# A change to a kernel

A Trainium2 kernel in raw Bass. Each change is traced through the code before it is run; then its result is given, and at the end why.

## The inputs

From the reference program:

~~~python
kernel_name = 'mk_gnn_preln_d1_gnn_r8_93fdd7'
_drawn_inputs = setup_inputs
def setup_inputs(seed: int=0):
    np.random.seed(seed)
    _w = jnp.asarray
    def _rec_inputs():
        import jax
        import jax.numpy as jnp
        _gk = jax.random.key(seed)
        x = -0.000202 + 1 * jax.random.normal(jax.random.fold_in(_gk, 1), (6250, 128), jnp.float32)
        _s = jax.random.randint(jax.random.fold_in(_gk, 2), (100000,), 0, 6250, jnp.int32)
        _d = jax.random.randint(jax.random.fold_in(_gk, 3), (100000,), 0, 6250, jnp.int32)
        _loop = jnp.arange(6250, dtype=jnp.int32)
        src = jnp.concatenate([_s, _d, _loop])
        dst = jnp.concatenate([_d, _s, _loop])
        _o = jnp.argsort(dst, stable=True)
        src = src[_o]
        dst = dst[_o]
        edge_type_3 = jax.random.randint(jax.random.fold_in(_gk, 12), (206250,), 0, 3, jnp.int32)
        node_type_3 = jax.random.randint(jax.random.fold_in(_gk, 13), (6250,), 0, 3, jnp.int32)
        return (x, src, dst, edge_type_3, node_type_3)
    x, src, dst, edge_type_3, node_type_3 = _rec_inputs()
    def _L0_gnn_setup():
        import jax, jax.numpy as jnp
        import numpy as np
        N_NODES = 6250
        N_EDGES = 100000
        D = 128
        T = 3
        NODE_IN = D + T * D
        key = jax.random.key(seed)
        ks = jax.random.split(key, 8)
        scale = 0.05
        return {'node_feature': jax.random.normal(ks[0], (N_NODES, D), jnp.float32), 'W_e': jax.random.normal(ks[1], (T, D, D), jnp.float32) * scale, 'b_e': jnp.zeros((T, D), jnp.float32), 'W_n': jax.random.normal(ks[2], (T, D, NODE_IN), jnp.float32) * scale, 'b_n': jnp.zeros((T, D), jnp.float32), 'edge_src': jax.random.randint(ks[3], (N_EDGES,), 0, N_NODES, jnp.int32), 'edge_dst': jax.random.randint(ks[4], (N_EDGES,), 0, N_NODES, jnp.int32), 'edge_type': jax.random.randint(ks[5], (N_EDGES,), 0, T, jnp.int32), 'node_type': jax.random.randint(ks[6], (N_NODES,), 0, T, jnp.int32)}
    _L0_gnn_all = _L0_gnn_setup()
    _L0_gnn_in = {k: v for k, v in _L0_gnn_all.items() if k in ('W_e', 'b_e', 'W_n', 'b_n')}
    del _L0_gnn_all
    return {'x': x, 'src': src, 'dst': dst, 'edge_type_3': edge_type_3, 'node_type_3': node_type_3, 'L0_gnn_W_e': _L0_gnn_in['W_e'], 'L0_gnn_b_e': _L0_gnn_in['b_e'], 'L0_gnn_W_n': _L0_gnn_in['W_n'], 'L0_gnn_b_n': _L0_gnn_in['b_n']}
def setup_inputs(seed=0):
    import zlib
    import numpy as np
    out = dict(_drawn_inputs(seed))
    spreads = {'L0_gnn_b_e': (0.0, 0.1), 'L0_gnn_b_n': (0.0, 0.1)}
    factors = {}
    for name, (base, spread) in spreads.items():
        noise = np.random.default_rng([zlib.crc32(name.encode()), seed]).standard_normal(out[name].shape)
        drawn = base * np.exp(spread * noise) if base else spread * noise
        out[name] = jnp.asarray(drawn.astype(out[name].dtype))
    for name, factor in factors.items():
        out[name] = (out[name] * factor).astype(out[name].dtype)
    return out
~~~

## The kernel

This version passes the check below. Parts that the changes do not touch are left out, as marked.

~~~python
import concourse.bass as bass
from concourse import mybir
from contextlib import ExitStack
F32 = mybir.dt.float32
I32 = mybir.dt.int32
BF16 = mybir.dt.bfloat16
F16 = mybir.dt.float16
ALU = mybir.AluOpType
ACT = mybir.ActivationFunctionType
AX_X = mybir.AxisListType.X
P = 128
T = 3
EPS = 1e-5
TPG = 4
GE = TPG * P
UN = 4
HN = 8
MN = 8
CHUNKS = (8, 24)
XB = 4
DEVIATE = (6, 18)
FAR = 1 << 20
PAD_SRC = 2666666
PAD_TYPE = -T * PAD_SRC
BATCHES = 22
BW = 2
WT = 15
WE = WT * P
LEAD = 4
SLOTS = 6
OFF = (0, 3, 9, 11)
WID = (8, 8, 7, 9)
WS = 9
MID = 9
WG = 20
D_OFF = (0, 4, 8, 12, 16, 20, 24, 29, 32, 35, 39, 43, 47, 51, 55)
D_WID = (9, 9, 8, 8, 8, 7, 7, 6, 7, 8, 8, 8, 8, 8, 9)
D_WS = 9
D_MID = 29
D_AT = 7
SL = 64
CUT = (0, 10, 20, 29, 39, 47, 55, 64)
UNITS = ((0, 1), (2, 3), (4, 5, 6))
OWN = ((0, 1, 2, 3), (5, 6, 7, 8), (10, 11, 12, 13, 14))
CROSS = (4, 9)
BG = BW * len(UNITS)
HALF = 64
LEFT = 32
HB = 49
HOTS = 3
WIDE = 8
WAKE = 10
MC = 7
SLOPE = 15.5
SLACK = 64
AHEAD = 72
def build(nc, x, src, dst, etype, ntype, w_e, b_e, w_n, b_n, out):
    N, D = x.shape
    E = src.shape[0]
    NB = -(-N // P)
    NF = N // P
    NR = N - NF * P
    NR16 = NR // 16 * 16
    G = -(-E // GE)
    GF = E // GE
    ER = E - GF * GE
    TD = T * D
    NW = BATCHES * BW
    E0 = E - NW * WE
    LR = LEAD + NW
    GD = -(-E0 // GE)
    NS = GD
    SF = E0 // GE
    SR = E0 - SF * GE
    PIECES = len(CUT) - 1
    NQ = T * BATCHES
    NA = LEFT + NB * P + SL
    NP = D // P + T
    SB_ = 2
    GB = SB_ + 1
    ES = SB_ * GE
    WC = (WT + 1) // 2
    EW = ES + WC * P
    JT = HB * D_WS
    COUNT = (P, GD - P)
    assert D == P and NR and ER and GF == G - 1 and NB == MC * 7 and NB == HB
    assert SF == GD - 1 and SR and LR <= HALF and LR % 16 == 0 and BW * SL <= 128 and max(D_WID) == D_WS and WT % 2 == 1
    assert HB * max(z - a for a, z in zip(CUT, CUT[1:])) <= 512 and CUT[-1] == SL
    assert 5 * EW <= T * NA and EW % 4 == 0 and OFF[-1] + WS == WG and D_OFF[-1] + D_WS == SL and T * JT < 2048
    assert LEFT >= D_MID and SLOPE * G * 1.0 <= N and P < GD <= 2 * P
    table = nc.dram_tensor("message_table", [NB * P, TD], F32, kind="Internal").ap()
    table_rows = table.rearrange("n (t d) -> (n t) d", t=T)
    kept_planes = nc.dram_tensor("kept_planes", [(T - 1) * MC, P, MC * 3 * D], BF16, kind="Internal").ap()
    own_hT = nc.dram_tensor("own_hT", [NB, D, P], F32, kind="Internal").ap()
    D0, D1 = 1, NS - 7
    def group_at(s):
        return NS - 1 - s
    DENSE = [("build", k) for k in range(BG)]
# ... lines 99 to 103 left out
    EARLY = BG
    SIZE = {"prod": 3, "finish": 9}
    BUILD_SIZE = (2, 2, 3)
    def size(piece):
        kind, i = piece
        return BUILD_SIZE[i % 3] if kind == "build" else SIZE[kind]
# ... lines 110 to 113 left out
        hand, at, room = {}, EARLY, 0.0
# ... lines 115 to 122 left out
    def touches(g, i):
        return SLOPE * g - SLACK - MID <= (i + 1) * P - 1 and SLOPE * g + AHEAD + WG > i * P
    def wide_touches(w, i):
        first = SLOPE / TPG * (E0 // P + w * WT)
        return first - SLACK - D_MID <= (i + 1) * P - 1 and first + AHEAD + SL > i * P
    def plan(hand):
        at = {i: s for s in range(D0, D1 + 1) for kind, i in hand[s] if kind == "prod"}
# ... lines 130 to 140 left out
    HAND = dealt([])
    for _ in range(6):
        HAND = dealt([f + 1 for f in plan(HAND)[4]])
    PROD_STEP, LAST, READY, ORDER, FIN = plan(HAND)
    def pieces(s):
        return HAND.get(s, [])
    LATE = [j for j in range(NB) if FIN[j] > LAST[NQ - 2] + 2]
    SECOND = LATE[1::2]
    def bank_last(j):
        return max([k for k in range(j) if (k in SECOND) == (j in SECOND)], default=None)
    STEPS = FIN[-1] + 3
    ADD_S, ADD_D, THROUGH = [], [], []
# ... lines 153 to 162 left out
    def sums_of(s):
        return [q for q in range(NQ) if LAST[q] + 1 == s]
    def turns_of(s):
        return [q for q in range(NQ) if LAST[q] + 1 == s]
    def adds_of(s):
        return [q for q in range(NQ) if LAST[q] + 2 == s]
    def fin_at(s):
        return [j for j in range(NB) if FIN[j] == s]
    SPLIT = (-1, -1, -1, 0, 0, 0, 2)
    def splits_at(s):
        return [m for m in range(MC) if SPLIT[m] == s]
    def kept_step(k):
        t, c = divmod(k, MC)
        a, z = (PROD_STEP[t * BATCHES * MC] if t else SPLIT[-1]) + 5, PROD_STEP[((t + 1) * BATCHES - 2) * MC]
        return a + (z - 6 - a) * c // (MC - 1)
    KEEP = [kept_step(k) for k in range((T - 1) * MC)]
    FETCH = [PROD_STEP[((k // MC + 1) * BATCHES - 1) * MC + k % MC] for k in range((T - 1) * MC)]
    def keeps_at(s):
        return [k for k in range((T - 1) * MC) if KEEP[k] == s]
    def fetches_at(s):
        return [k for k in range((T - 1) * MC) if FETCH[k] == s]
    with ExitStack() as ctx:
        def sb(name, shape, dt=F32):
            return ctx.enter_context(nc.sbuf_tensor(name, shape, dt))
        def sem(name):
            return ctx.enter_context(nc.semaphore(name))
# ... lines 189 to 194 left out
        def prep(a, k):
            return a[:, k * EW:(k + 1) * EW]
        def near(a):
            return a[:, 0:ES].rearrange("p (b j) -> p b j", b=SB_)
        def far(a):
            return a[:, ES:EW]
        e_src, e_dst, e_typ = (prep(flat, k).bitcast(I32) for k in range(3))
        e_rel, e_ok = (prep(flat, k) for k in (3, 4))
        e_idx = rows[:, 0:SB_, :, :].rearrange("p s u d -> p s (u d)")
        e_key = prep(mem, 0)
        FW = EW - ES
# ... lines 206 to 208 left out
        AB = HB * BW * SL
        KEPT = [u for own in OWN for u in own]
        JW = HB * sum(D_WID[u] for u in KEPT)
        JAT = {u: HB * sum(D_WID[v] for v in KEPT if v < u) for u in KEPT}
        JB = max(AB, NB * D)
        arena = sb("arena", [P, JB + -(-JW // 2)])
        counts = [arena[:, a * AB // 2:(a + 1) * AB // 2].bitcast(F16).rearrange("p (h c) -> p h c", h=HB)
                  for a in range(2)]
        jhot = arena[:, JB:].bitcast(BF16)
        xb = arena[:, 0:NB * D]
        wn_raw = arena[:, NB * D:NB * D + T * NP * D].rearrange("p (t i) -> p t i", t=T)
        lhot = sb("lhot", [P, len(KEPT), P], BF16)
        jmid = {u: sb(f"jmid{u}", [P, 2, HB * D_WID[u]], BF16) for u in CROSS}
        lmid = {u: sb(f"lmid{u}", [P, 2, P], BF16) for u in CROSS}
        onehot = sb("onehot", [P, 4, TPG, T * WS])
        iota_c = sb("iota_c", [P, 1])
        iota_j = sb("iota_j", [P, HB * D_WS], F16)
        iota_l = sb("iota_l", [P, P], F16)
        ident = sb("ident", [P, P])
        lo = sb("lo", [P, GB])
        mid = sb("mid", [P, GB])
        bound = sb("bound", [P, GB])
        all_ok = sb("all_ok", [P, 1])
        rest_row = sb("rest_row", [1, 1])
        idx = sb("idx", [P, NS, TPG], I32)
        key = sb("key", [P, GD, TPG], F16)
        jkey = sb("jkey", [P, NW, 2 * WC])
        lkey = sb("lkey", [P, NW, 2 * WC])
        col_s = sb("col_s", [1, -(-GD // 4) * 4], I32)
        col_d = sb("col_d", [1, BATCHES, 4], I32)
        flag = sb("flag", [1, 4], I32)
        we_raw = spare[:, 0:TD].rearrange("p (t i) -> p t i", t=T)
        bias = [spare[0:3, (1 + k) * TD:(2 + k) * TD] for k in range(2)]
        bias_p = spare[0:3, 3 * TD:5 * TD].rearrange("t (k o) -> t k o", k=2)
        bias_h = spare[0:3, 5 * TD:6 * TD].bitcast(BF16).rearrange("t (k o) -> t k o", k=2)
        nt_raw = spare[:, 7 * TD:7 * TD + P].bitcast(I32)
        nt_f = spare[:, 7 * TD + P:7 * TD + 2 * P]
        iota_p = spare[:, 7 * TD + 2 * P:7 * TD + 3 * P]
        e_aux = spare[:, 7 * TD + 3 * P:7 * TD + 5 * P].bitcast(I32)
        off_v = spare[:, 7 * TD + 5 * P:7 * TD + 5 * P + WC]
        upper = spare[:, 7 * TD + 5 * P + 2 * WC:7 * TD + 5 * P + 2 * WC + 1]
        wid_v = spare[:, 7 * TD + 5 * P + WC:7 * TD + 5 * P + 2 * WC]
        weT = sb("weT", [P, TD])
        wnT = sb("wnT", [P, NP, TD])
        be_all = sb("be_all", [P, TD], BF16)
        bn_all = sb("bn_all", [P, TD], BF16)
        ones = sb("ones", [P, P], BF16)
        pick = sb("pick", [3, 2])
        ntT = sb("ntT", [P, NB])
        mask = sb("mask", [P, T, NB])
        stats = sb("stats", [P, 4, 6])
        mv = sb("mv", [P, NB, 2])
        std = sb("std", [P, NB])
        rstd = sb("rstd", [P, NB])
        nbias = sb("nbias", [P, NB])
        eps = sb("eps", [P, 1])
        zero = sb("zero", [P, 1])
        warm = sb("warm", [P, 1])
        work = sb("work", [P, 3 * MC * D + 4 * D])
        msg = work[:, 0:4 * TD].rearrange("p (s t) -> p s t", s=4)
        more = rows[:, SB_:SLOTS, :, :].rearrange("p s u d -> p (s u d)")
        def msg_at(i):
            s = i % MN
            return msg[:, s, :] if s < UN else more[:, (s - UN) * TD:(s - UN + 1) * TD]
        h = work[:, 4 * TD:4 * TD + 4 * D].rearrange("p (s d) -> p s d", s=4)
        hT = work[:, 4 * TD + 4 * D:4 * TD + 12 * D].rearrange("p (s d) -> p s d", s=HN)
        st = [work[:, a * MC * D:(a + 1) * MC * D].rearrange("p (h d) -> p h d", h=MC) for a in range(3)]
        raw = st[0]
        made = work[:, MC * D:MC * D + MC * 3 * D // 2].bitcast(BF16).rearrange("p (h v d) -> p h v d", h=MC, v=3)
        hT_own = work[:, 3 * MC * D:3 * MC * D + 4 * D].rearrange("p (s d) -> p s d", s=4)
        fb_h_own = work[:, 0:D]
        fb_hT_own = work[:, D:2 * D]
        xr = sb("xr", [P, 4, D])
        slots = sb("slots", [BW * SL, 2, D])
        ps = [ctx.enter_context(nc.psum_tensor(f"ps{i}", [P, 512], F32)) for i in range(8)]
        psT = ps[0:2]
        psH = [ps[2], ps[3], ps[6], ps[7]]
        psE = ps[4:6]
        psS = ps[0]
        psI = ps[1]
        psB = ps[2:5]
        psQ = ps[5:7]
        psF = ps[7]
        def sums_bank(j):
            return psQ[(NQ - 2) % 2] if j in SECOND else psF
        edges_in = sem("edges_in")
        x_in = [sem(f"x_in{i}") for i in range(3)]
        we_in = sem("we_in")
        wn_in = sem("wn_in")
        bias_in = sem("bias_in")
        small_in = sem("small_in")
        zeroed = sem("zeroed")
        consts = sem("consts")
        windows = sem("windows")
        ident_ok = sem("ident_ok")
        types_ok = sem("types_ok")
        bias_ok = sem("bias_ok")
        pads = sem("pads")
        xpad = sem("xpad")
        dv = sem("dv")
        w_t = sem("w_t")
        w_c = sem("w_c")
        stat = sem("stat")
        var_ok = sem("var_ok")
        std_ok = sem("std_ok")
        norm_ok = sem("norm_ok")
        idx_ok = sem("idx_ok")
        key_ok = sem("key_ok")
        jkey_ok = sem("jkey_ok")
        low_ok = sem("low_ok")
        turn_t = sem("turn_t")
        turn_a = sem("turn_a")
        turn_d = sem("turn_d")
        ok_all = sem("ok_all")
        edge_done = sem("edge_done")
        ctl_ok = sem("ctl_ok")
        acc_zero = sem("acc_zero")
        h_ok = sem("h_ok")
        h_t = sem("h_t")
        hT_ok = sem("hT_ok")
        tab_mm = sem("tab_mm")
        tab_msg = [sem(f"tab_msg{i}") for i in range(UN)]
        tab_out = [sem(f"tab_out{i}") for i in range(MN)]
        landed = [sem(f"landed{i}") for i in range(SLOTS)]
        hot_ok = sem("hot_ok")
        grp_mm = sem("grp_mm")
        acc_add = sem("acc_add")
        m_in = [sem(f"m_in{i}") for i in range(3)]
        m_top = sem("m_top")
        m_rest = sem("m_rest")
        m_mid = sem("m_mid")
        m_low = sem("m_low")
        k_in = sem("k_in")
        k_top = sem("k_top")
        k_rest = sem("k_rest")
        k_mid = sem("k_mid")
        k_low = sem("k_low")
        k_out = sem("k_out")
        plane_in = [sem(f"plane_in{c}") for c in range(MC)]
        dhot_ok = sem("dhot_ok")
        d_build = sem("d_build")
        d_count = sem("d_count")
        d_prod = sem("d_prod")
        d_sum = sem("d_sum")
        d_turn = sem("d_turn")
        x_ld = [sem(f"x_ld{i}") for i in range(4)]
        o_st = [sem(f"o_st{i}") for i in range(4)]
        hT_out = [sem(f"hT_out{i}") for i in range(HN)]
        hT_ld = [sem(f"hT_ld{i}") for i in range(4)]
        fin_mm = sem("fin_mm")
        fin_part = sem("fin_part")
        fin_ok = sem("fin_ok")
        fb_free = sem("fb_free")
        fb_in = sem("fb_in")
        fb_go = sem("fb_go")
        fb_land = sem("fb_land")
        fb_hot = sem("fb_hot")
        fb_mm = sem("fb_mm")
        fb_add = sem("fb_add")
        fb_iota = sem("fb_iota")
        fb_zero = sem("fb_zero")
        fb_x = sem("fb_x")
        fb_h = sem("fb_h")
        fb_t = sem("fb_t")
        fb_hT = sem("fb_hT")
        fb_fin = sem("fb_fin")
        fb_part = sem("fb_part")
        fb_row = sem("fb_row")
        fb_out = sem("fb_out")
        fb_iw = arena[:, 0:TD]
        fb_one = arena[:, TD:TD + TPG * TD].rearrange("p (u w) -> p u w", u=TPG)
        fb_key = [arena[:, 5 * TD + k * TPG:5 * TD + (k + 1) * TPG] for k in range(2)]
        fb_raw = arena[:, 5 * TD + 4 * TPG:5 * TD + 7 * TPG].bitcast(I32).rearrange("p (a u) -> p a u", a=3)
        fb_idx = arena[:, 5 * TD + 3 * TPG:5 * TD + 4 * TPG].bitcast(I32)
        fb_stage = arena[:, 6 * TD:7 * TD].rearrange("p (t d) -> p t d", t=T)
        ROWS_OUT = [16 * len(range(s, NB, MN)) for s in range(MN)]
        SETS = "AAAAAADDDADADDA"
        IDX, LOW, KEY, PAIR, OK, TYP = 4, 6, 7, 9, 13, 14
        TURN_AT = (22, 24, 26, 28, 30, 32, 34, 36, 41, 42, 44, 45, 46)
        SHARED = 35
        ZEROES = -(-(T * NA - 5 * EW) // GE)
        EDGE_LOADS = 3 * 6 + 2
        G16 = (SF - P) // 16 * 16
        CUTS = (0,) + CHUNKS + (NB,)
        X_PARTS = -(-(NF - CHUNKS[1]) // XB)
        def blk(i):
            return slice(i * D, (i + 1) * D)
        def act_has(i):
            return i % 2 == 0 or i < SHARED
        def wide_keys(to, m):
            n = 2 * TPG
            b = (m - PAIR) // 2
            return (to[:, :, b * n:(b + 1) * n].rearrange("p w (c h) -> p c h w", h=2),
                    psE[m % 2][:, :].rearrange("p (c h w) -> p c h w", h=2, w=HALF)[:, :, :, LEAD:LR])
        def bank_of(i, p):
            return i // 3 * PIECES + p
        def set_sem(m):
            e = SETS[m]
            return turn_a if e == "A" else turn_d, SETS[:m + 1].count(e)
        block = ctx.enter_context(nc.Block())
        @block.sync
        def _(sp):
            def load_x_rows(a, b, c):
                sp.dma_start(xb[:, a * D:b * D],
                             x[a * P:b * P, :].rearrange("(b p) d -> p b d", p=P)).then_inc(x_in[c], 16)
            arrays = ((e_src, src), (e_typ, etype), (e_dst, dst))
            def first_groups(to, e0):
                sp.dma_start(near(to)[0:P, 0, :], e0[0:P * GE]
                             .rearrange("(r j) -> r j", j=GE)).then_inc(edges_in, 16)
            def more_groups(to, e0):
                sp.dma_start(near(to)[0:G16, 1, :], e0[P * GE:(P + G16) * GE]
                             .rearrange("(r j) -> r j", j=GE)).then_inc(edges_in, 16)
            def last_groups(to, e0):
                sp.dma_start(near(to)[G16:SF - P, 1, :], e0[(P + G16) * GE:SF * GE]
                             .rearrange("(r j) -> r j", j=GE)).then_inc(edges_in, 16)
                sp.dma_start(near(to)[SF - P:GD - P, 1, 0:SR], e0[SF * GE:E0]
                             .rearrange("(r j) -> r j", r=1)).then_inc(edges_in, 16)
            def dense_tiles(e0):
                return e0[E0 - LEAD * WE:E].rearrange("(w u j) -> w u j", u=WT, j=P)
            def dense_rows(to, e0):
                here = far(to).rearrange("p (c j) -> p c j", j=P)
                for h in range(2):
                    sp.dma_start(here[h * HALF:h * HALF + LR, 0:WC - h, :],
                                 dense_tiles(e0)[:, h:WT:2, :]).then_inc(edges_in, 16)
            for c in range(2):
                load_x_rows(CUTS[c], CUTS[c + 1], c)
# ... lines 435 to 440 left out
            for h in range(2):
                sp.dma_start(e_aux[h * HALF:h * HALF + LR, :].rearrange("w (a j) -> w a j", a=2),
                             dense_tiles(dst)[:, 0:D_AT + 1:D_AT, :]).then_inc(edges_in, 16)
            for a in arrays:
                last_groups(*a)
            for i in range(NB):
                sp.wait_ge(hT_ok, i + 1)
                sp.dma_start(own_hT[i, :, :], hT[:, i % HN, :]).then_inc(hT_out[i % HN], 16)
                sp.wait_ge(tab_msg[i % UN], i // UN + 1)
                sp.dma_start(table[i * P:(i + 1) * P, :], msg_at(i)).then_inc(tab_out[i % MN], 16)
                if i < X_PARTS:
                    a = CHUNKS[1] + i * XB
                    load_x_rows(a, min(a + XB, NF), 2)
                if i == X_PARTS:
                    sp.wait_ge(xpad, 1)
                    sp.dma_start(xb[0:NR16, NF * D:NB * D], x[NF * P:NF * P + NR16, :]).then_inc(x_in[2], 16)
                    sp.dma_start(xb[NR16:NR, NF * D:NB * D], x[NF * P + NR16:N, :]).then_inc(x_in[2], 16)
            for s in range(HN):
                sp.wait_ge(hT_out[s], 16 * len(range(s, NB, HN)))
            for s in range(MN):
                sp.wait_ge(tab_out[s], ROWS_OUT[s])
            def load_planes(m):
                if m >= 3:
                    sp.wait_ge(m_low, m - 2)
                sp.dma_start(st[m % 3][:, :, :], table[m * MC * P:(m + 1) * MC * P, 0:D]
                             .rearrange("(h p) d -> p h d", p=P)).then_inc(m_in[m % 3], 16)
            def load_raw(k):
                t, c = k // MC + 1, k % MC
                if k == 0:
                    sp.wait_ge(m_low, MC)
                else:
                    sp.wait_ge(k_low, k)
                sp.dma_start(raw[:, :, :], table[c * MC * P:(c + 1) * MC * P, t * D:(t + 1) * D]
                             .rearrange("(h p) d -> p h d", p=P)).then_inc(k_in, 16)
            def keep(k):
                sp.wait_ge(k_low, k + 1)
                sp.dma_start(kept_planes[k, :, :], made.rearrange("p h v d -> p (h v d)")).then_inc(k_out, 16)
            def fetch(k):
                t, c = k // MC + 1, k % MC
                sp.wait_ge(k_out, 16 * (k + 1))
                sp.wait_ge(d_prod, (t * BATCHES - 1) * MC + c + 1)
                sp.dma_start(planes[:, c * MC:(c + 1) * MC, :, :].rearrange("p h v d -> p (h v d)"),
                             kept_planes[k, :, :]).then_inc(plane_in[c], 16)
            def load_x(j):
                i = ORDER[j]
                if j >= 4:
                    sp.wait_ge(o_st[j % 4], 16 * (j // 4))
                n = min(P, N - i * P)
                sp.dma_start(xr[0:n, j % 4, :], x[i * P:i * P + n, :]).then_inc(x_ld[j % 4], 16)
                sp.dma_start(hT_own[:, j % 4, :], own_hT[i, :, :]).then_inc(hT_ld[j % 4], 16)
            def store(j):
                i = ORDER[j]
                sp.wait_ge(fin_ok, j + 1)
                n = min(P, N - i * P)
                sp.dma_start(out[i * P:i * P + n, :], xr[0:n, j % 4, :]).then_inc(o_st[j % 4], 16)
            for m in splits_at(-1):
                load_planes(m)
            for j in range(3):
                load_x(j)
            for m in splits_at(0):
                load_planes(m)
            for s in range(STEPS):
                for m in splits_at(s + 1):
                    load_planes(m)
                for k in keeps_at(s + 1):
                    load_raw(k)
                for k in keeps_at(s - 2):
                    keep(k)
                for j in fin_at(s - 2):
                    store(j)
                    if j + 3 < NB:
                        load_x(j + 3)
                for k in fetches_at(s):
                    fetch(k)
            for a in range(4):
                sp.wait_ge(o_st[a], 16 * len(range(a, NB, 4)))
        @block.gpsimd
        def _(pool):
            pool.iota(iota_p, [[1, P]], base=0, channel_multiplier=0,
                      allow_small_or_imprecise_dtypes=True).then_inc(consts, 1)
            pool.iota(iota_c[:, :], [[0, 1]], base=0, channel_multiplier=1,
                      allow_small_or_imprecise_dtypes=True).then_inc(consts, 1)
            pool.memset(xb[:, NF * D:NB * D], 0.0).then_inc(xpad, 1)
            pool.memset(e_src[:, GE:EW], PAD_SRC).then_inc(pads, 1)
            pool.memset(e_typ[:, GE:EW], PAD_TYPE).then_inc(pads, 1)
            pool.memset(e_aux, FAR)
            pool.memset(e_dst[:, GE:EW], FAR).then_inc(pads, 1)
            pool.iota(bound[:, 0:SB_], [[4 * P, SB_]], base=0, channel_multiplier=4,
                      allow_small_or_imprecise_dtypes=True).then_inc(consts, 1)
            pool.iota(bound[:, SB_:GB], [[0, 1]], base=E0 // P - LEAD * WT, channel_multiplier=WT,
                      allow_small_or_imprecise_dtypes=True).then_inc(consts, 1)
            pool.iota(iota_j[:, :], [[1, HB * D_WS]], base=1, channel_multiplier=0,
                      allow_small_or_imprecise_dtypes=True).then_inc(consts, 1)
            pool.iota(iota_l[:, :], [[1, P]], base=1, channel_multiplier=0,
                      allow_small_or_imprecise_dtypes=True).then_inc(consts, 1)
            for k in range(ZEROES):
                pool.wait_ge(h_ok, CHUNKS[0] + k + 1)
                a = 5 * EW + k * GE
                pool.memset(flat[:, a:min(a + GE, T * NA)], 0.0).then_inc(acc_zero, 1)
            for done, array in enumerate((1, 0, 3, 2, 4)):
                pool.wait_ge(edge_done, done + 1)
                for k in range(4):
                    a = array * EW + k * EW // 4
                    pool.memset(flat[:, a:a + EW // 4], 0.0).then_inc(acc_zero, 1)
            pool.wait_ge(turn_a, IDX + SB_)
            for s in range(MN):
                pool.wait_ge(tab_out[s], ROWS_OUT[s])
            for s in range(NS):
                if s >= SLOTS:
                    pool.wait_ge(grp_mm, s - (SLOTS - 1))
                for u in range(TPG):
                    pool.indirect_dma_start(
                        out=rows[:, s % SLOTS, u, :], out_offset=None, in_=table_rows,
                        in_offset=bass.IndirectOffsetOnAxis(ap=idx[:, group_at(s), u:u + 1], axis=0),
                    ).then_inc(landed[s % SLOTS], 16)
            pool.wait_ge(ctl_ok, 1)
            rest = pool.value_load(flag[0:1, 0:1], min_val=0, max_val=1)
            with pool.If(rest > 0):
                pool.wait_ge(d_prod, NQ * MC)
                pool.wait_ge(grp_mm, NS)
                pool.wait_ge(d_build, NQ * BW * PIECES)
                pool.iota(fb_iw, [[1, TD]], base=1, channel_multiplier=0,
                          allow_small_or_imprecise_dtypes=True).then_inc(fb_iota, 1)
                turns = pool.alloc_register("turns")
                pool.reg_mov(turns, 1)
                with pool.Fori(0, G) as r:
                    pool.wait_ge(fb_go, pool.snap(turns, min_val=1))
                    pool.reg_add(turns, turns, 1)
                    for u in range(TPG):
                        pool.indirect_dma_start(
                            out=rows[:, 0, u, :], out_offset=None, in_=table_rows,
                            in_offset=bass.IndirectOffsetOnAxis(ap=fb_idx[:, u:u + 1], axis=0),
                        ).then_inc(fb_land, 16)
        @block.tensor
        def _(pe):
            n = [0]
            def weight(a):
                if n[0] >= 2:
                    pe.wait_ge(w_c, n[0] - 1)
                pe.transpose(psT[n[0] % 2][:, 0:P], a, ident[:, :]).then_inc(w_t, 1)
                n[0] += 1
            pe.wait_ge(consts, 6)
            for k in range(WAKE):
                pe.matmul(psE[k % 2][:, 0:HB * WIDE], iota_l[:, :], iota_j[:, 0:HB * WIDE], start=True, stop=True)
            pe.wait_ge(ident_ok, 1)
            pe.wait_ge(we_in, 16)
            for t in range(T):
                weight(we_raw[:, t, :])
            def tr(i):
                pe.wait_ge(h_ok, i + 1)
                pe.transpose(psT[i % 2][:, 0:P], h[:, i % UN, :], ident[:, :]).then_inc(h_t, 1)
            def mm(i):
                s = i % UN
                if i >= UN:
                    pe.wait_ge(tab_msg[s], i // UN)
                if i == 0:
                    pe.wait_ge(hT_ok, 1)
                    pe.matmul(psH[s][:, 0:TD], hT[:, i % HN, :], weT[:, :], start=True, stop=False)
                    pe.wait_ge(bias_ok, 1)
                    pe.matmul(psH[s][:, 0:TD], ones[:, :], be_all[:, :], start=False, stop=True).then_inc(tab_mm, 1)
                    return
                pe.matmul(psH[s][:, 0:TD], ones[:, :], be_all[:, :], start=True, stop=False)
                pe.wait_ge(hT_ok, i + 1)
                pe.matmul(psH[s][:, 0:TD], hT[:, i % HN, :], weT[:, :], start=False, stop=True).then_inc(tab_mm, 1)
            def turn(m, n, cols):
                if m >= 2:
                    pe.wait_ge(*set_sem(m - 2))
                for u in range(n):
                    t = pe.transpose(psE[m % 2][:, u * P:(u + 1) * P], cols(u), ident[:, :])
                t.then_inc(turn_t, 1)
            def row(m, n, col):
                pe.wait_ge(*set_sem(m - 2))
                for b in range(n):
                    t = pe.matmul(psE[m % 2][0:1, b * P:(b + 1) * P], col(b), ident[:, :], start=True, stop=True)
                t.then_inc(turn_t, 1)
            def part(u):
                return slice(u * P, (u + 1) * P)
            pe.wait_ge(w_c, n[0])
            tr(0)
            for i in range(NB):
                if i + 1 < NB:
                    tr(i + 1)
                mm(i)
                if i in TURN_AT:
                    m = TURN_AT.index(i)
                    if m < IDX:
# ... lines 627 to 653 left out
            def gathered(s):
                pe.wait_ge(landed[s % SLOTS], 16 * TPG * (s // SLOTS + 1))
                pe.wait_ge(hot_ok, s + 1)
                if s >= 1:
                    pe.wait_ge(acc_add, ADD_S[s - 1])
                to = psS[:, 0:T * WG].rearrange("p (t w) -> p t w", t=T)
                for u in range(TPG):
                    m = pe.matmul(to[:, :, OFF[u]:OFF[u] + WS], rows[:, s % SLOTS, u, :],
                                  onehot[:, s % 4, u, :].rearrange("p (t w) -> p t w", t=T),
                                  start=(u == 0), stop=(u == TPG - 1), skip_group_check=True)
                m.then_inc(grp_mm, 1)
            def hots(i, u):
                if u in CROSS:
                    return lmid[u][:, i // 3 % 2, :], jmid[u][:, i // 3 % 2, :]
                return lhot[:, KEPT.index(u), :], jhot[:, JAT[u]:JAT[u] + HB * D_WID[u]]
# ... lines 669 to 698 left out
            def turn_slots(q):
                pe.wait_ge(d_sum, q + 1)
                pe.transpose(psQ[q % 2][:, 3 * D:3 * D + BW * SL], slots[:, q % 2, :],
                             ident[0:BW * SL, 0:BW * SL]).then_inc(d_turn, 1)
# ... lines 703 to 769 left out
            def weight(o, a):
                act.wait_ge(w_t, n[0] + 1)
                act.copy(o, psT[n[0] % 2][:, 0:a]).then_inc(w_c, 1)
                n[0] += 1
            def deviations(c):
                a, b = CUTS[c], CUTS[c + 1]
                act.wait_ge(var_ok, c + 1)
                act.activation(std[:, a:b], mv[:, a:b, 1], ACT.Sqrt, bias=eps[:, 0:1]).then_inc(std_ok, 1)
            def norm(i):
                act.activation(h[:, i % UN, :], xb[:, blk(i)], ACT.Relu, scale=rstd[:, i:i + 1],
                               bias=nbias[:, i:i + 1]).then_inc(h_ok, 1)
            def copy_t(i):
                act.wait_ge(h_t, i + 1)
                if i >= HN:
                    act.wait_ge(tab_mm, i - HN + 1)
                    act.wait_ge(hT_out[i % HN], 16 * (i // HN))
                act.copy(hT[:, i % HN, :], psT[i % 2][:, 0:P]).then_inc(hT_ok, 1)
            def relu(i):
                act.wait_ge(tab_mm, i + 1)
                if i >= MN:
                    act.wait_ge(tab_out[i % MN], 16 * (i // MN))
                act.activation(msg_at(i), psH[i % UN][:, 0:TD], ACT.Relu).then_inc(tab_msg[i % UN], 1)
            def take(m):
                act.wait_ge(turn_t, m + 1)
                if m < IDX:
                    act.copy(wnT[:, m, :], psE[m % 2][:, 0:TD]).then_inc(turn_a, 1)
                    return
                if m < LOW:
                    b = m - IDX
                    act.copy(idx[:, b * P:b * P + COUNT[b], :].rearrange("p g u -> p u g"),
                             psE[m % 2][:, :].rearrange("p (u g) -> p u g", u=TPG)[:, :, 0:COUNT[b]]).then_inc(turn_a, 1)
                    return
                act.copy(*wide_keys(jkey, m)).then_inc(turn_a, 1)
# ... lines 803 to 824 left out
            def counted(i):
                q, k = divmod(i, BG)
                if k == 0 and q >= 2:
                    act.wait_ge(d_prod, (q - 1) * MC)
                for p in UNITS[i % 3]:
                    m, n = bank_of(i, p), CUT[p + 1] - CUT[p]
                    a = k // 3 * SL + CUT[p]
                    act.wait_ge(d_build, m + 1)
                    act.copy(counts[q % 2][:, :, a:a + n],
                             psB[m % 3][:, 0:HB * n].rearrange("p (w h) -> p h w", w=n)).then_inc(d_count, 1)
            def plane_top(m):
                act.wait_ge(m_in[m % 3], 16 * (m // 3 + 1))
                act.copy(planes[:, m * MC:(m + 1) * MC, 0, :], st[m % 3][:, :, :]).then_inc(m_top, 1)
            def plane_mid(m):
                act.wait_ge(m_rest, m + 1)
                act.copy(planes[:, m * MC:(m + 1) * MC, 1, :], st[m % 3][:, :, :]).then_inc(m_mid, 1)
            def kept_top(k):
                act.wait_ge(k_in, 16 * (k + 1))
                if k == 0:
                    act.wait_ge(m_low, MC)
                else:
                    act.wait_ge(k_out, 16 * k)
                act.copy(made[:, :, 0, :], raw[:, :, :]).then_inc(k_top, 1)
            def kept_mid(k):
                act.wait_ge(k_rest, k + 1)
                act.copy(made[:, :, 1, :], raw[:, :, :]).then_inc(k_mid, 1)
# ... lines 851 to 894 left out
                def again(i, n, at):
                    act.wait_ge(fb_row, i + 1)
                    act.dma_start(xr[0:n, 0, :], x[at, :]).then_inc(fb_x, 16)
                    act.wait_ge(fb_x, i * 16 + 16)
                    act.activation(fb_h_own, xr[:, 0, :], ACT.Relu, scale=rstd[:, bass.ds(i, 1)],
                                   bias=nbias[:, bass.ds(i, 1)]).then_inc(fb_h, 1)
                    act.copy(fb_stage[:, :, :], nodes[:, :, bass.ds(i * P, P)])
                    act.wait_ge(fb_t, i + 1)
                    act.copy(fb_hT_own, psF[:, TD:TD + P]).then_inc(fb_hT, 1)
                    act.wait_ge(fb_row, i + 2)
                    act.dma_start(out[at, :], xr[0:n, 0, :]).then_inc(fb_out, 16)
                    act.wait_ge(fb_out, i * 16 + 16)
# ... lines 907 to 910 left out
        def _(dve):
            c = [0]
            def link(ins):
                c[0] += 1
                ins.then_inc(dv, 1)
                dve.wait_ge(dv, c[0])
# ... lines 917 to 923 left out
            for h in range(2):
                for n in range(WC):
                    u = min(2 * n + h, WT - 1)
                    dve.memset(off_v[h * HALF:(h + 1) * HALF, n:n + 1], float(D_OFF[u]))
                    m = dve.memset(wid_v[h * HALF:(h + 1) * HALF, n:n + 1], float(D_WID[u]))
            m.then_inc(windows, 1)
            dve.memset(bn_all[:, :], 0.0)
            dve.memset(col_s[:, :], 0)
            dve.memset(col_d[:, :, :], 0)
            dve.wait_ge(consts, 2)
            dve.tensor_scalar(ident[:, :], iota_p, iota_c[:, 0:1], None, ALU.is_equal).then_inc(ident_ok, 1)
            for k in range(2):
                link(dve.tensor_scalar(pick[:, k:k + 1], iota_c[0:3, 0:1], float(k + 1), -1.0, ALU.is_ge, ALU.mult))
            dve.wait_ge(consts, 4)
            link(dve.tensor_scalar(upper[:, :], iota_c[:, 0:1], float(HALF), float(WT * HALF), ALU.is_ge, ALU.mult))
            link(dve.tensor_tensor(bound[:, SB_:GB], bound[:, SB_:GB], upper[:, :], ALU.subtract))
            def three_rows(b, to):
                part, top = bias_p, bias_h
                left = bias[b]
                for k in range(2):
                    link(dve.tensor_copy(top[:, k, :], left))
                    link(dve.scalar_tensor_tensor(out=part[:, k, :], in0=top[:, k, :], scalar=pick[:, k:k + 1], in1=left,
                                                  op0=ALU.mult, op1=ALU.add))
                    left = part[:, k, :]
                return dve.tensor_copy(to, left)
            def sums(i):
                dve.bn_stats(stats[:, i % 4, :], xb[:, blk(i)]).then_inc(stat, 1)
            def moments(i):
                dve.wait_ge(stat, i + 1)
                return dve.bn_aggr(mv[:, i, :], stats[:, i % 4, :])
            def chunk_stats(a, b, whole=True):
                sums(a)
                for i in range(a, b):
                    if i + 1 < b:
                        sums(i + 1)
                    m = moments(i)
                if whole:
                    m.then_inc(var_ok, 1)
            def inverses(k):
                a, b = CUTS[k], CUTS[k + 1]
                dve.wait_ge(std_ok, k + 1)
                link(dve.reciprocal(rstd[:, a:b], std[:, a:b]))
                dve.scalar_tensor_tensor(out=nbias[:, a:b], in0=mv[:, a:b, 0], scalar=-1.0, in1=rstd[:, a:b],
                                         op0=ALU.mult, op1=ALU.mult).then_inc(norm_ok, 1)
            def relu(i):
                dve.wait_ge(tab_mm, i + 1)
                if i >= MN:
                    dve.wait_ge(tab_out[i % MN], 16 * (i // MN))
                dve.tensor_scalar(msg_at(i), psH[i % UN][:, 0:TD], 0.0, None, ALU.max).then_inc(tab_msg[i % UN], 1)
            dve.wait_ge(x_in[0], 16)
            chunk_stats(CUTS[0], CUTS[1])
            inverses(0)
            dve.wait_ge(bias_in, 32)
            three_rows(0, be_all[0:3, :]).then_inc(bias_ok, 1)
            dve.wait_ge(x_in[1], 16)
            chunk_stats(CUTS[1], CUTS[2])
            inverses(1)
            dve.wait_ge(x_in[2], 16 * (X_PARTS + 2))
            chunk_stats(CUTS[2], CUTS[3])
            def parts(a, u):
                return near(a)[:, :, u * P:(u + 1) * P]
            def tile(a, u):
                return far(a)[:, u * P:(u + 1) * P]
            def level(a):
                return a[:, 0:SB_].unsqueeze(2)
            dve.wait_ge(edges_in, 16 * EDGE_LOADS)
            dve.wait_ge(consts, 6)
            dve.wait_ge(windows, 1)
            dve.scalar_tensor_tensor(out=e_idx, in0=near(e_src), scalar=float(T), in1=near(e_typ),
                                     op0=ALU.mult, op1=ALU.add).then_inc(idx_ok, 1)
            dve.tensor_reduce(mid[:, 0:SB_], parts(e_dst, 2), AX_X, ALU.min)
            dve.tensor_reduce(mid[:, SB_:GB], e_aux[:, P:2 * P], AX_X, ALU.min)
            dve.tensor_reduce(lo[:, 0:SB_], near(e_dst), AX_X, ALU.min)
            link(dve.tensor_reduce(lo[:, SB_:GB], e_aux[:, 0:P], AX_X, ALU.min))
            inverses(2)
            dve.scalar_tensor_tensor(out=lo[:, 0:SB_], in0=mid[:, 0:SB_], scalar=float(MID), in1=lo[:, 0:SB_],
                                     op0=ALU.subtract, op1=ALU.min)
            link(dve.scalar_tensor_tensor(out=lo[:, SB_:GB], in0=mid[:, SB_:GB], scalar=float(D_MID), in1=lo[:, SB_:GB],
                                          op0=ALU.subtract, op1=ALU.min))
            dve.sem_inc(low_ok, 1)
            link(dve.tensor_scalar(bound[:, :], bound[:, :], SLOPE / 4, float(SLACK), ALU.mult, ALU.subtract))
            link(dve.tensor_tensor(mid[:, :], lo[:, :], bound[:, :], ALU.subtract))
            link(dve.tensor_scalar(mid[:, :], mid[:, :], float(SLACK + AHEAD), float(FAR), ALU.is_gt, ALU.mult))
            link(dve.tensor_tensor(bound[:, :], bound[:, :], mid[:, :], ALU.add))
            for u in range(TPG):
                dve.scalar_tensor_tensor(out=parts(e_rel, u), in0=parts(e_dst, u), scalar=float(OFF[u]),
                                         in1=level(lo).to_broadcast([P, SB_, P]),
                                         op0=ALU.subtract, op1=ALU.subtract)
            for u in range(WC):
                dve.scalar_tensor_tensor(out=tile(e_rel, u), in0=tile(e_dst, u), scalar=off_v[:, u:u + 1],
                                         in1=lo[:, SB_:GB].to_broadcast([P, P]), op0=ALU.subtract, op1=ALU.subtract)
            dve.tensor_tensor(near(e_key), near(e_dst), level(bound).to_broadcast([P, SB_, GE]), ALU.is_ge)
            link(dve.tensor_tensor(far(e_key), far(e_dst), bound[:, SB_:GB].to_broadcast([P, FW]), ALU.is_ge))
            dve.sem_inc(edge_done, 1)
            link(dve.scalar_tensor_tensor(out=e_ok, in0=e_rel, scalar=0.0, in1=e_key, op0=ALU.is_ge, op1=ALU.mult))
            for u in range(TPG):
                dve.scalar_tensor_tensor(out=parts(e_ok, u), in0=parts(e_rel, u), scalar=float(WID[u]),
                                         in1=parts(e_ok, u), op0=ALU.is_lt, op1=ALU.mult)
            for u in range(WC):
                m = dve.scalar_tensor_tensor(out=tile(e_ok, u), in0=tile(e_rel, u), scalar=wid_v[:, u:u + 1],
                                             in1=tile(e_ok, u), op0=ALU.is_lt, op1=ALU.mult)
            link(m)
            link(dve.scalar_tensor_tensor(out=near(e_key), in0=near(e_typ), scalar=float(WS),
                                          in1=near(e_rel), op0=ALU.mult, op1=ALU.add))
            dve.scalar_tensor_tensor(out=near(e_key), in0=near(e_key), scalar=1.0, in1=near(e_ok),
                                     op0=ALU.add, op1=ALU.mult).then_inc(key_ok, 1)
            link(dve.tensor_scalar(e_hi, far(e_src), 7, None, ALU.arith_shift_right))
            dve.scalar_tensor_tensor(out=e_jlo[:, 1, :], in0=e_hi, scalar=-float(P), in1=far(e_src),
                                     op0=ALU.mult, op1=ALU.add)
            link(dve.scalar_tensor_tensor(out=e_jlo[:, 0, :], in0=far(e_typ), scalar=float(JT), in1=e_hi,
                                          op0=ALU.mult, op1=ALU.add))
            dve.sem_inc(edge_done, 1)
            link(dve.scalar_tensor_tensor(out=e_jlo[:, 0, :], in0=far(e_rel), scalar=float(HB), in1=e_jlo[:, 0, :],
                                          op0=ALU.mult, op1=ALU.add))
            dve.sem_inc(edge_done, 1)
            link(dve.scalar_tensor_tensor(out=e_jlo[:, 0, :], in0=e_jlo[:, 0, :], scalar=1.0,
                                          in1=far(e_ok), op0=ALU.add, op1=ALU.mult))
            dve.sem_inc(jkey_ok, 1)
            three_rows(1, bn_all[0:3, :])
            shape = [P, TPG, T * WS]
            iota_n = psI[:, 0:P]
            iota_b = iota_n[:, 0:T * WS].unsqueeze(1).to_broadcast(shape)
            def hot(s):
                if s >= 4:
                    dve.wait_ge(grp_mm, s - 3)
                dve.tensor_tensor(onehot[:, s % 4, :, :], iota_b, key[:, group_at(s), :].unsqueeze(2).to_broadcast(shape),
                                  ALU.is_equal).then_inc(hot_ok, 1)
            def dense_hot(i):
                q, k = divmod(i, BG)
                t, b = divmod(q, BATCHES)
                w, kind = b * BW + k // 3, k % 3
                if i >= 3:
                    dve.wait_ge(d_build, bank_of(i - 3, UNITS[kind][-1]) + 1)
                def column_hot(to, u):
                    dve.tensor_scalar(to, iota_j[:, 0:HB * D_WID[u]], float(t * JT), jkey[:, w, u:u + 1],
                                      ALU.add, ALU.is_equal)
                numbers = iota_l[:, :] if i < 2 else iota_n
                for u in OWN[kind]:
                    column_hot(jhot[:, JAT[u]:JAT[u] + HB * D_WID[u]], u)
                if kind < 2:
                    u = CROSS[kind]
                    column_hot(jmid[u][:, i // 3 % 2, :], u)
                    dve.tensor_tensor(lmid[u][:, i // 3 % 2, :], numbers, lkey[:, w, u:u + 1].to_broadcast([P, P]),
                                      ALU.is_equal)
                u, n = OWN[kind][0], len(OWN[kind])
                at = KEPT.index(u)
                full = [P, n, P]
                dve.tensor_tensor(lhot[:, at:at + n, :], numbers.unsqueeze(1).to_broadcast(full),
                                  lkey[:, w, u:u + n].unsqueeze(2).to_broadcast(full),
                                  ALU.is_equal).then_inc(dhot_ok, 1)
            def taken(m, to, n):
                dve.wait_ge(turn_t, m + 1)
                return to.rearrange("p g u -> p u g"), psE[m % 2][:, :].rearrange("p (u g) -> p u g", u=TPG)[:, :, 0:n]
            def take_low():
                dve.wait_ge(turn_t, LOW + 1)
                got = psE[LOW % 2]
                dve.tensor_scalar(col_s[:, 0:GD], got[0:1, 0:GD], float(LEFT), None, ALU.add)
                dve.tensor_scalar(col_d[:, :, 0:BW], got[0:1, SB_ * P + LEAD:SB_ * P + LR].rearrange("p (b k) -> p b k", k=BW),
                                  float(LEFT), None, ALU.add).then_inc(turn_d, 1)
            def take_key(b):
                dve.tensor_copy(*taken(KEY + b, key[:, b * P:b * P + COUNT[b], :], COUNT[b])).then_inc(turn_d, 1)
            def take_low_bits(b):
                m = PAIR + 2 * b + 1
                dve.wait_ge(turn_t, m + 1)
                to, got = wide_keys(lkey, m)
                dve.tensor_scalar(to, got, 1.0, None, ALU.add).then_inc(turn_d, 1)
            relu(SHARED)
            link(dve.scalar_tensor_tensor(out=e_ok, in0=e_typ, scalar=0.0, in1=e_ok, op0=ALU.is_lt, op1=ALU.max))
            dve.sem_inc(edge_done, 1)
            relu(SHARED + 2)
            link(dve.tensor_reduce(all_ok[:, :], e_ok, AX_X, ALU.min))
            dve.sem_inc(ok_all, 1)
            dve.sem_inc(edge_done, 1)
            relu(SHARED + 4)
            take_low()
            take_key(0)
            relu(SHARED + 6)
            take_key(1)
            dve.wait_ge(turn_a, 1)
            own = wnT[:, 0, :].rearrange("p (t o) -> p t o", t=T)
            dve.tensor_tensor(own, own, ident[:, :].unsqueeze(1).to_broadcast([P, T, D]), ALU.add)
            relu(SHARED + 8)
            take_low_bits(0)
            dve.wait_ge(small_in, 32)
            dve.tensor_copy(nt_f, nt_raw).then_inc(types_ok, 1)
            relu(SHARED + 10)
            dve.wait_ge(turn_a, SETS[:PAIR + 1].count("A"))
            dve.wait_ge(turn_d, SETS[:PAIR + 2].count("D"))
            dense_hot(0)
            relu(SHARED + 12)
            take_low_bits(1)
            dve.wait_ge(turn_a, SETS[:PAIR + 3].count("A"))
            dve.wait_ge(turn_d, SETS[:PAIR + 4].count("D"))
            dense_hot(1)
            assert SHARED + 12 == NB - 2
            dve.wait_ge(turn_t, OK + 1)
            link(dve.tensor_reduce(rest_row[:, :], psE[OK % 2][0:1, 0:P], AX_X, ALU.min))
# ... lines 1121 to 1124 left out
            def at_col(reg, width):
                return bass.ds(dve.snap(reg, min_val=0, max_val=NA - width), width)
            def add_to(there, sums_, count):
                if count > 1:
                    dve.wait_ge(acc_add, count - 1)
                dve.tensor_tensor(there, sums_, there, ALU.add).then_inc(acc_add, 1)
            def add(s):
                g = group_at(s)
                if s == 0 or g % 4 == 3:
                    dve.load(cols, col_s[0:1, g - g % 4:g - g % 4 + 4])
                dve.wait_ge(grp_mm, s + 1)
                add_to(acc[:, :, at_col(cols[g % 4], WG)], psS[:, 0:T * WG].rearrange("p (t w) -> p t w", t=T), ADD_S[s])
            def dense_add(q):
                t, b = divmod(q, BATCHES)
                dve.load(dense_cols, col_d[0:1, b, :])
                dve.wait_ge(d_turn, q + 1)
                for k in range(BW):
                    add_to(acc[:, t, at_col(dense_cols[k], SL)], psQ[q % 2][:, 3 * D + k * SL:3 * D + (k + 1) * SL],
                           ADD_D[q] - BW + k + 1)
            def dense_sum(q):
                dve.wait_ge(d_prod, (q + 1) * MC)
                if q >= 2:
                    dve.wait_ge(d_turn, q - 1)
                dve.tensor_reduce(slots[:, q % 2, :], psQ[q % 2][0:BW * SL, 0:3 * D].rearrange("p (v d) -> p d v", v=3),
                                  AX_X, ALU.add).then_inc(d_sum, 1)
            def plane_rest(m):
                dve.wait_ge(m_top, m + 1)
                dve.tensor_tensor(st[m % 3][:, :, :], st[m % 3][:, :, :], planes[:, m * MC:(m + 1) * MC, 0, :],
                                  ALU.subtract).then_inc(m_rest, 1)
            def plane_low(m):
                dve.wait_ge(m_mid, m + 1)
                dve.tensor_tensor(planes[:, m * MC:(m + 1) * MC, 2, :], st[m % 3][:, :, :],
                                  planes[:, m * MC:(m + 1) * MC, 1, :], ALU.subtract).then_inc(m_low, 1)
            def kept_rest(k):
                dve.wait_ge(k_top, k + 1)
                dve.tensor_tensor(raw[:, :, :], raw[:, :, :], made[:, :, 0, :], ALU.subtract).then_inc(k_rest, 1)
            def kept_low(k):
                dve.wait_ge(k_mid, k + 1)
                dve.tensor_tensor(made[:, :, 2, :], raw[:, :, :], made[:, :, 1, :], ALU.subtract).then_inc(k_low, 1)
            def finish(j):
                i = ORDER[j]
                dve.wait_ge(x_ld[j % 4], 16 * (j // 4 + 1))
                dve.wait_ge(fin_mm, j + 1)
                for t in range(T):
                    if t:
                        dve.wait_ge(fin_part, (T - 1) * j + t)
                    dve.scalar_tensor_tensor(out=xr[:, j % 4, :], in0=sums_bank(j)[:, t * D:(t + 1) * D], scalar=mask[:, t, i:i + 1],
                                             in1=xr[:, j % 4, :], op0=ALU.mult, op1=ALU.add).then_inc(
                                                 fin_part if t < T - 1 else fin_ok, 1)
# ... lines 1174 to 1218 left out
            with dve.If(rest > 0):
# ... lines 1220 to 1249 left out
                dve.memset(fb_raw[:, 0, :], 0)
                dve.memset(fb_raw[:, 1, :], PAD_TYPE)
                dve.memset(fb_raw[:, 2, :], 0)
                dve.drain()
# ... lines 1254 to 1265 left out
_INS = ["x", "src", "dst", "edge_type_3", "node_type_3", "L0_gnn_W_e", "L0_gnn_b_e", "L0_gnn_W_n", "L0_gnn_b_n"]
def kernel(**inputs):
# ... lines 1268 to 1273 left out
    for name in _INS:
        a = _np.ascontiguousarray(inputs[name])
        arrays[f"in_{name}_dram"] = a
        args.append(nc.dram_tensor(f"in_{name}_dram", a.shape, _mybir.dt.from_np(a.dtype), kind="ExternalInput").ap())
    shape = _np.shape(inputs["x"])
    out = nc.dram_tensor("out_dram", shape, _mybir.dt.float32, kind="ExternalOutput").ap()
# ... lines 1280 to 1283 left out
~~~

## The check

Each version is built for the chip and then run in the instruction-level simulator with its race detector on. The run must end, and the outputs must be finite and agree with the reference within bounds. A version can fail by a data race, a semaphore race, a deadlock, NaN or inf, wrong values, a read of memory that it has not written, or a refusal by the build. The simulator fills memory that was never written with NaN and refuses most reads of bytes that still belong to an earlier tile. The race detector takes semaphore waits and drains, with what follows from them, as order. Queue order serves between TensorE's matmuls and transposes, except in the row-tile case below; on another engine it does not order a compute instruction's write after an earlier compute instruction's read, whatever the distance. It also counts as data races, when nothing orders them, two engines on one PSUM bank and 32-partition quadrant, reads included; two matmuls from different row tiles of one tiling mode into one bank and quadrant; and two Pool instructions in which different Q7 cores both read or both write the same 16 partitions, the cores being counted from each operand's start partition. A wait on an engine's compute instruction covers its earlier compute instructions. Most reads of SBUF or PSUM bytes last written under another tensor's name are refused, padding included.

## Change 1, to the kernel above

~~~diff
--- before.py
+++ after.py
@@ -300,6 +300,7 @@
         zeroed = sem("zeroed")
         consts = sem("consts")
         windows = sem("windows")
+        lead_ok = sem("lead_ok")
         ident_ok = sem("ident_ok")
         types_ok = sem("types_ok")
         bias_ok = sem("bias_ok")
@@ -533,6 +534,10 @@
                       allow_small_or_imprecise_dtypes=True).then_inc(consts, 1)
             pool.iota(iota_l[:, :], [[1, P]], base=1, channel_multiplier=0,
                       allow_small_or_imprecise_dtypes=True).then_inc(consts, 1)
+            pool.wait_ge(edges_in, 16 * EDGE_LOADS)
+            for h in range(2):
+                m = pool.memset(far(e_typ)[h * HALF:h * HALF + LEAD, :], PAD_TYPE)
+            m.then_inc(lead_ok, 1)
             for k in range(ZEROES):
                 pool.wait_ge(h_ok, CHUNKS[0] + k + 1)
                 a = 5 * EW + k * GE
@@ -1027,6 +1032,7 @@
                                           in1=near(e_rel), op0=ALU.mult, op1=ALU.add))
             dve.scalar_tensor_tensor(out=near(e_key), in0=near(e_key), scalar=1.0, in1=near(e_ok),
                                      op0=ALU.add, op1=ALU.mult).then_inc(key_ok, 1)
+            dve.wait_ge(lead_ok, 1)
             link(dve.tensor_scalar(e_hi, far(e_src), 7, None, ALU.arith_shift_right))
             dve.scalar_tensor_tensor(out=e_jlo[:, 1, :], in0=e_hi, scalar=-float(P), in1=far(e_src),
                                      op0=ALU.mult, op1=ALU.add)
~~~

### Trace

1. The diff, hunk by hunk.
- Hunk 1 adds semaphore `lead_ok`.
- Hunk 2, on Pool: waits on `edges_in` for `16 * EDGE_LOADS`, does two memsets of `far(e_typ)` rows `h*HALF : h*HALF+LEAD` to `PAD_TYPE`, and increments `lead_ok` on the second. The buffer is `flat`.
- Hunk 3, on VectorE: waits on `lead_ok` ≥ 1 before the `e_hi` shift.

2. Shapes. E = 206250, NW = 44, WE = 1920, E0 = 206250 − 84480 = 121770, LR = 48, GD = 238, ES = 1024, WC = 8, EW = 2048. `far(e_typ)` is columns 1024..2047 of `prep(flat, 2)`, as I32. h=0 writes partitions 0..3 and h=1 writes partitions 64..67. `PAD_TYPE` = −7999998 is the value already set into `e_typ` as int32, below 2^24. The target is SBUF, 4-byte aligned, and the starts 0 and 64 are quadrant starts. Both operands are legal for Pool.

3. Can the wait value be met, and only by the full set? EDGE_LOADS = 20 gives 320. Per array there are `first_groups` 1, `more_groups` 1, `last_groups` 2 and `dense_rows` 2, so 6 × 3 = 18, plus 2 `e_aux` loads = 20. This agrees with the constant, and 320 is the total, the value VectorE also waits for. `lead_ok` has one increment and one wait at 1, so no other increment can meet it.

4. Does Pool's wait close a cycle? The printed edge loads come before `for i in range(NB)` on SP and carry no printed wait. Lines 435–440 are left out. The signals `pads`, `xpad` and `consts` are all issued by Pool above the new wait. Below it come `acc_zero` and the gathers, and none of these feeds an edge load. VectorE reaches `lead_ok` only after its own `edges_in` wait, and Pool's memsets need nothing from VectorE. No deadlock follows.

5. Earlier writers of the new memset's bytes. `dense_rows` writes partitions 0..47 and 64..111 of `far(e_typ)`, and the wait for 320 orders the memsets after it. The earlier `pool.memset(e_typ[:, GE:EW], PAD_TYPE).then_inc(pads, 1)` writes the same bytes from Pool. It reaches the new memset only through `pads` → SP → DMA → `edges_in`, and no wait on `pads` is printed. That link lies in left-out lines.

6. Which Q7 cores do the two new memsets use? The Trainium skill, "GPSIMD Engine Reference", gives core k partitions 16k..16k+15 and warns that consecutive Pool instructions are no barrier between cores. The check counts cores from each operand's start partition.
- h=0 starts at 0, so core 0 writes partitions 0..3.
- h=1 starts at 64, so core 0 writes partitions 64..67.
- The two lie in different 16-partition groups, so they do not clash with each other.

7. h=1 against its full-height Pool neighbours, where core 4 serves 64..79.
- Earlier: the `xb`, `e_src`, `e_typ`, `e_aux` and `e_dst` memsets and the iotas. Pool has no printed wait on them. They are covered only if the chain in step 5 exists, since `e_dst`'s `pads` increment covers the earlier ones. The four iotas after it write `bound`, `iota_j` and `iota_l`, which are other bytes.
- Later: `pool.memset(flat[:, a:min(a + GE, T * NA)], 0.0)`, k=0, with a = 5·2048 = 10240. It writes `flat` on partitions 64..79 with core 4, after waiting only for `h_ok` ≥ 9. ScalarE's `h_ok` at block 8 needs `inverses(1)`, which VectorE issues before its `lead_ok` wait. Nothing orders it after h=1, and Pool never waits on `lead_ok`.
- The columns differ, 10240+ against 5120..6143. The check's rule names two Pool instructions with different cores writing the same 16 partitions and states no byte overlap. As worded, this pair meets the rule on every schedule.

8. The later clearing of `e_typ`. The order (1, 0, 3, 2, 4) clears array 2 at `edge_done` ≥ 4, which VectorE signals after `lead_ok`. That closes it.

9. VectorE readers of `e_typ`. Before `lead_ok` it reads only `near(e_typ)` (`e_idx`, `e_key`), which is columns 0..1023 and disjoint from the memsets. The `far(e_typ)` read into `e_jlo` and the full read `in0=e_typ ... is_lt ... max` come after the new wait.

10. Values. The lead rows now get a negative type, so `e_jlo[:, 0, :]` changes there. `wide_keys` takes only `LEAD:LR`, which drops those rows. The `is_lt`/`max` step marks lead rows as ok, so they no longer force the fallback. Those edges lie below E0 and are checked through `near`. The results should hold.

11. Weighing. Semaphore counts, deadlock, legality and values all close. The fault met first should be the h=1 memset: it runs on core 0 over partitions 64..67, and no semaphore separates it from the core-4 memset of `flat` that follows. The unprinted `pads` link is a second, possible source. A pass would need the core rule to apply only to overlapping bytes, with `dve.wait_ge(lead_ok, 1)` and that link closing the rest. The forecast is a data race.

Verdict before the run: it fails with a data race (chance of passing: 45 in 100).

### Result

The version failed with a data race.

~~~text
RaceCondition: Serialization hazard (Pool instruction with Q7 core 4 writing SBUF partitions 64-79 then Pool instruction with Q7 core 0 writing SBUF partitions 64-79): the earlier instruction is Pool instruction #16 and engine Pool is only synchronized with Pool instructions through #12 when the current instruction issues; two Q7 cores both reading, or both writing, the same 16 SBUF partitions at the same time can corrupt data and hang the Pool engine (seen on trn2 hardware). Make the Pool engine wait for the earlier instruction's completion before it issues the current one.
Earlier instruction:
I-662 :  PL Iota out=[dt.float16@iota_l_set:[[128, 128], [1, 128]]] pattern=[[1, 128]] base=1 channel_multiplier=0  update:S[consts]++1
Current instruction:
I-665 :  PL Memset out=[dt.int32@acc_set+1227776:[[19104, 4], [1, 1024]]] mode=Const constant=4286967298  update:S[lead_ok]++1
~~~

## Trying a fix

The message pairs Pool instruction #16, the `iota_l` iota (core 4 on partitions 64-79), with the new h=1 memset, which starts at partition 64 and so gives those partitions to core 0. The offset confirms it: 64 * 19104 + 5120 = 1227776. Counting back from #16, #12 is the `e_dst` memset, so the chain through `edges_in` reaches only that far. Both `bound` iotas, `iota_j` and `iota_l` follow it uncovered. Step 7 set them aside for writing other bytes, but the rule counts partitions. The line at fault is the new `pool.memset(far(e_typ)[h * HALF:h * HALF + LEAD, :], PAD_TYPE)`. Pool has to wait for `iota_l` before it. The mirror slip stands after it: the `flat` memsets put core 4 back on 64-79, so Pool also needs `lead_ok` first. Waits on Pool keep the work there.

~~~diff
--- before.py
+++ after.py
@@ -536,7 +536,9 @@
                       allow_small_or_imprecise_dtypes=True).then_inc(consts, 1)
             pool.wait_ge(edges_in, 16 * EDGE_LOADS)
+            pool.wait_ge(consts, 6)
             for h in range(2):
                 m = pool.memset(far(e_typ)[h * HALF:h * HALF + LEAD, :], PAD_TYPE)
             m.then_inc(lead_ok, 1)
+            pool.wait_ge(lead_ok, 1)
             for k in range(ZEROES):
                 pool.wait_ge(h_ok, CHUNKS[0] + k + 1)
~~~

`consts` has exactly six printed increments, all from Pool, the last on `iota_l`, so a wait for 6 covers every earlier Pool instruction. `lead_ok` at 1 covers both new memsets before core 4 writes partitions 64-79 again. Neither wait needs a later instruction, so no deadlock is expected. The remaining risk is a hidden fault in the changed values or in a left-out reader of `e_typ`; the lead columns are dropped by `LEAD:LR`, so a pass is likely. Chance of passing: 91 in 100.

The patched version passed the check.

The run confirms that the two waits together clear the check; the patched version was not run on a chip. The patch cures the fault with real order and keeps both memsets on Pool. No run tested the `consts` wait without `pool.wait_ge(lead_ok, 1)`, so the need for `pool.wait_ge(lead_ok, 1)` is not proven by a run. What is given up is overlap between cores: none may start the first `flat` memset before the h=1 memset completes.

## Why change 1 failed

The rule comes from the check and the message: different Q7 cores, counted from each operand's start partition, must not both write, or both read, the same 16 partitions unordered, whatever the tensors. In the kernel before the change every printed Pool iota and memset starts at partition 0, so each group of 16 keeps one core.

The message reports corruption and hangs on trn2. No run of this version on a chip is shown.

The trace in hindsight. Right instruction and rule, wrong partner. Step 6 decided it by placing h=1 on core 0 over 64..67.

Step 7 set the four iotas aside as "other bytes", and the reported partner is one of them. Step 11's "fault met first", the following `flat` memset, is false: the preceding iota came first.

That second pair is not run alone; the patched version orders it with `pool.wait_ge(lead_ok, 1)`.

Steps 4, 5 and 7 rested on left-out lines: SP's loads, the `pads` link and ScalarE's waits. Synchronization through #12 likely confirms the `pads` link. The message settles that byte overlap is not needed.

To carry over. When the start partition of a new Pool instruction's operand gives 16 partitions to another Q7 core than an earlier or later Pool instruction does, and both write or both read them, check that Pool waits for the first to complete before it issues the second, even when the tensors differ.
